# Sequence-boundary waits on the output stores and the projection banks, and the matmul order of the attention scores

A Trainium2 kernel in raw Bass, reviewed for correctness before it was run.

## The reference

~~~python
import numpy as np
import jax
import jax.numpy as jnp
def _softmax(x, axis=-1):
    return jax.nn.softmax(x, axis=axis)
def _gelu(x):
    return jax.nn.gelu(x, approximate=True)
def _silu(x):
    return jax.nn.silu(x)
def _sigmoid(x):
    return jax.nn.sigmoid(x)
def _layernorm(x, axis=-1, eps=1e-05):
    m = jnp.mean(x, axis=axis, keepdims=True)
    v = jnp.var(x, axis=axis, keepdims=True)
    return (x - m) / jnp.sqrt(v + eps)
def _scatter_add(tgt, idx, src, axis=0):
    return tgt.at[idx].add(src)
def _segment_sum(src, seg, n):
    return jax.ops.segment_sum(src, seg, n)
kernel_name = 'mk_seq_preln_d1_jaxref_r4_85541d'
def setup_inputs(seed: int=0):
    np.random.seed(seed)
    _w = jnp.asarray
    def _L0_attn_setup():
        import jax, jax.numpy as jnp
        import numpy as np
        B, T, D, H = (64, 128, 256, 256)
        key = jax.random.key(seed)
        k1, k2, k3 = jax.random.split(key, 3)
        scale = 0.02
        return {'x': jax.random.normal(k1, (B, T, D), dtype=jnp.float32), 'Wi': jax.random.normal(k2, (H, D), dtype=jnp.float32) * scale, 'bi': jnp.zeros((H,), dtype=jnp.float32), 'Wh': jax.random.normal(k3, (H, H), dtype=jnp.float32) * scale, 'bh': jnp.zeros((H,), dtype=jnp.float32)}
    _L0_attn_in = _L0_attn_setup()
    def _L0_ffn_setup():
        import jax, jax.numpy as jnp
        import numpy as np
        B, T, D = (4, 512, 256)
        H, DH, E, SEL = (8, 64, 5, 2)
        def _topk_mask(logits, k):
            _, idx = jax.lax.top_k(logits, k)
            return jnp.sum(jax.nn.one_hot(idx, logits.shape[-1], dtype=logits.dtype), axis=-2)
        key = jax.random.key(seed)
        ks = jax.random.split(key, 7)
        s = 0.02
        x = jax.random.normal(ks[0], (B, T, D), dtype=jnp.float32)
        Wq = jax.random.normal(ks[1], (D, H * DH), dtype=jnp.float32) * s
        Wk = jax.random.normal(ks[2], (D, H * DH), dtype=jnp.float32) * s
        Ws = jax.random.normal(ks[3], (D, H * E), dtype=jnp.float32) * s
        Wd = jax.random.normal(ks[4], (D, H * E), dtype=jnp.float32) * s
        Wv = jax.random.normal(ks[5], (E, D, DH), dtype=jnp.float32) * s
        Wo = jax.random.normal(ks[6], (E, DH, D), dtype=jnp.float32) * s
        return {'x': x, 'Wq': Wq, 'Wk': Wk, 'Ws': Ws, 'Wd': Wd, 'Wv': Wv, 'Wo': Wo}
    _L0_ffn_in = _L0_ffn_setup()
    _d = {'L0_attn_x': _L0_attn_in['x'], 'L0_attn_Wi': _L0_attn_in['Wi'], 'L0_attn_bi': _L0_attn_in['bi'], 'L0_attn_Wh': _L0_attn_in['Wh'], 'L0_attn_bh': _L0_attn_in['bh'], 'L0_ffn_Wq': _L0_ffn_in['Wq'], 'L0_ffn_Wk': _L0_ffn_in['Wk'], 'L0_ffn_Ws': _L0_ffn_in['Ws'], 'L0_ffn_Wd': _L0_ffn_in['Wd'], 'L0_ffn_Wv': _L0_ffn_in['Wv'], 'L0_ffn_Wo': _L0_ffn_in['Wo']}
    _x0 = _d['L0_attn_x']
    _d['L0_attn_x'] = jax.random.normal(jax.random.fold_in(jax.random.key(seed), 1), (2, 2048, 256), dtype=_x0.dtype)
    del _x0
    return _d
def reference(L0_attn_x, L0_attn_Wi, L0_attn_bi, L0_attn_Wh, L0_attn_bh, L0_ffn_Wq, L0_ffn_Wk, L0_ffn_Ws, L0_ffn_Wd, L0_ffn_Wv, L0_ffn_Wo):
    def _L0_attn_ref(x, Wi, bi, Wh, bh):
        import jax, jax.numpy as jnp
        import numpy as np
        B, T, D, H = (64, 128, 256, 256)
        xi = jnp.einsum('btd,hd->bth', x, Wi) + bi
        def step(h, xt):
            h_new = jnp.tanh(xt + h @ Wh.T + bh)
            return (h_new, h_new)
        h0 = jnp.zeros((x.shape[0], Wh.shape[0]), dtype=x.dtype)
        _, hs = jax.lax.scan(step, h0, jnp.swapaxes(xi, 0, 1))
        return jnp.swapaxes(hs, 0, 1)
    def _L0_ffn_ref(x, Wq, Wk, Ws, Wd, Wv, Wo):
        import jax, jax.numpy as jnp
        import numpy as np
        B, T, D = (4, 512, 256)
        H, DH, E, SEL = (8, 64, 5, 2)
        def _topk_mask(logits, k):
            _, idx = jax.lax.top_k(logits, k)
            return jnp.sum(jax.nn.one_hot(idx, logits.shape[-1], dtype=logits.dtype), axis=-2)
        e, d, dh = Wv.shape
        h = Wq.shape[1] // dh
        b, t, _ = x.shape
        scale = dh ** (-0.5)
        q = (x @ Wq).reshape(b, t, h, dh).transpose(0, 2, 1, 3)
        k = (x @ Wk).reshape(b, t, h, dh).transpose(0, 2, 1, 3)
        gl_v = (x @ Ws).reshape(b, t, h, e)
        wv = _topk_mask(gl_v, SEL) * jax.nn.sigmoid(gl_v)
        xv = jnp.einsum('btd,edk->btek', x, Wv)
        v = jnp.einsum('bthe,btek->bhtk', wv, xv)
        scores = jnp.einsum('bhid,bhjd->bhij', q * scale, k)
        probs = jax.nn.softmax(scores, axis=-1)
        attn = jnp.einsum('bhij,bhjd->bihd', probs, v)
        gl_o = (x @ Wd).reshape(b, t, h, e)
        mask_o = _topk_mask(gl_o, SEL)
        out = jnp.einsum('bthe,bthk,ekd->btd', mask_o, attn, Wo)
        return out
    x = L0_attn_x
    x = x + _L0_attn_ref(_layernorm(x, axis=-1), L0_attn_Wi, L0_attn_bi, L0_attn_Wh, L0_attn_bh)
    x = x + _L0_ffn_ref(_layernorm(x, axis=-1), L0_ffn_Wq, L0_ffn_Wk, L0_ffn_Ws, L0_ffn_Wd, L0_ffn_Wv, L0_ffn_Wo)
    return x
_drawn_inputs = setup_inputs
def setup_inputs(seed=0):
    import zlib
    import numpy as np
    out = dict(_drawn_inputs(seed))
    spreads = {'L0_attn_bi': (0.0, 0.1), 'L0_attn_bh': (0.0, 0.1)}
    factors = {'L0_ffn_Wq': 8.0,
     'L0_ffn_Wk': 8.0,
     'L0_ffn_Ws': 7.448,
     'L0_ffn_Wd': 5.795,
     'L0_ffn_Wv': 2.752,
     'L0_ffn_Wo': 2.773}
    for name, (base, spread) in spreads.items():
        noise = np.random.default_rng([zlib.crc32(name.encode()), seed]).standard_normal(out[name].shape)
        drawn = base * np.exp(spread * noise) if base else spread * noise
        out[name] = jnp.asarray(drawn.astype(out[name].dtype))
    for name, factor in factors.items():
        out[name] = (out[name] * factor).astype(out[name].dtype)
    return out
~~~

## The kernel before

This version passed the check below.

Parts that the change does not touch are left out, as marked.

~~~python
from contextlib import ExitStack
import concourse.bass as bass
from concourse import mybir
F32 = mybir.dt.float32
F32R = mybir.dt.float32r
I32 = mybir.dt.int32
ALU = mybir.AluOpType
ACT = mybir.ActivationFunctionType
AX = mybir.AxisListType
RMAX = bass.bass_isa.ReduceOp.max
P = 128
B, T, D = 2, 2048, 256
DC = D // P
H, DH, E, SEL = 8, 64, 5, 2
EPS = 1e-5
C = P // B
L = T // C
WARM = 16
TOLERANCE = 2.0 ** -21
JT = T // P
XV = E * DH
GL = 2 * H * E
PAIRS = H // 2
def build(nc, x, wi_t, wh_t, bi, bh, wq, wk, w_tok, wo, out):
    dram = {
        name: nc.dram_tensor(name, shape, F32, kind="Internal").ap()
# ... lines 27 to 32 left out
    with ExitStack() as ctx:
        ident = ctx.enter_context(nc.sbuf_tensor("ident", [P, P], F32))
        gates = ctx.enter_context(nc.sbuf_tensor("gates", [P, B * JT, 2 * H, E], F32))
        prepare(nc, dram, x, wi_t, wh_t, bi, bh, w_tok, ident, gates)
        attend(nc, dram, wq, wk, wo, ident, gates, out)
def rsqrt(v, link, y, var, tmp, tmp_bits, var_bits, y_bits):
    link(v.tensor_scalar(tmp_bits, var_bits, 1, None, ALU.logical_shift_right))
    link(v.tensor_scalar(y_bits, tmp_bits, -1.0, float(0x5F3759DF), ALU.mult, ALU.add))
    for _ in range(4):
# ... lines 42 to 45 left out
def prepare(nc, dram, x, wi_t, wh_t, bi, bh, w_tok, ident, gates):
    with ExitStack() as ctx:
        def sb(name, shape, dt=F32):
            return ctx.enter_context(nc.sbuf_tensor(name, shape, dt))
        def psum(name):
            return ctx.enter_context(nc.psum_tensor(name, [P, 512], F32))
        def sem(name):
            return ctx.enter_context(nc.semaphore(name))
# ... lines 54 to 90 left out
        G = L // 4
        GROUPS = [2, 3, 0, 1]
        PAIR_ORDER = [j for g in GROUPS for j in range(g * G // 2, (g + 1) * G // 2)]
# ... lines 94 to 100 left out
        def statistics(lo, n):
# ... lines 102 to 107 left out
            link(v.tensor_tensor(a, a, a, ALU.mult))
            link(v.tensor_scalar(mean[:, s], mean[:, s], 0.5, None, ALU.mult))
            link(v.tensor_scalar(b2, b2, 1.0 / D, EPS, ALU.mult, ALU.add))
            link(v.scalar_tensor_tensor(var[:, s], a, 0.25, b2, ALU.mult, ALU.add))
            rsqrt(v, link, rstd[:, s], var[:, s], a, a.bitcast(I32), var[:, s].bitcast(I32),
                  rstd[:, s].bitcast(I32))
        with nc.Block() as block:
# ... lines 115 to 152 left out
            def _(dve_eng):
# ... lines 154 to 189 left out
                v.tensor_reduce(worst[:, 0:1], diff[:].rearrange("p k b c -> p (k b c)"), AX.X, ALU.max,
                                apply_absolute_value=True).then_inc(mismatch, 1)
                dve_eng.wait_ge(reduced, 1)
                v.tensor_scalar(flag[:], worst[:, 1:2], TOLERANCE, None, ALU.is_gt).then_inc(flagged, 1)
                dve_eng.wait_ge(flagged, 1)
                again = v.value_load(flag[0:1, 0:1], min_val=0, max_val=1)
# ... lines 196 to 212 left out
                for d in range(1, E):
# ... lines 214 to 216 left out
                    link(v.tensor_tensor(rank[:, :, :, d:E], rank[:, :, :, d:E], gt, ALU.subtract))
                v.tensor_scalar(rank[:], rank[:], SEL - 0.5, None, ALU.is_lt).then_inc(compared, 1)
                dve_eng.wait_ge(compared, 1)
                v.tensor_copy(gates[:, :, H:2 * H, :], rank[:, :, H:2 * H, :])
                sig = logit[:, :, 0:H, :]
                dve_eng.wait_ge(exp_done, 1)
                link(v.tensor_scalar(sig, sig, 1.0, None, ALU.add))
                link(v.reciprocal(sig, sig))
                link(v.tensor_tensor(gates[:, :, 0:H, :], rank[:, :, 0:H, :], sig, ALU.mult))
            @block.tensor
            def _(pe):
# ... lines 228 to 234 left out
                def transposes1(lo, hi):
                    for n in range(lo, hi):
# ... lines 237 to 241 left out
                        transpose_pair(n, PAIR_ORDER[n], tp, tp1)
                def x_part(q, s, alone=False):
                    for m in range(DC):
                        for k in range(DC):
# ... lines 246 to 250 left out
                def h_part(parity, steps, slot):
                    for k in range(DC):
                        pe.wait_ge(h_ready, steps * 2 - 1 + k)
                        for m in range(DC):
                            last = nc.tensor.matmul(z[parity][m][:, 0:P], wh_sb[:, k, m * P:(m + 1) * P],
                                                    h_t[:, k, slot, :], start=False, stop=(k == DC - 1))
                            if k == DC - 1:
                                last.then_inc(z_ready, 1)
# ... lines 259 to 270 left out
                pe.wait_ge(tp1_act, L // 4)
                x_part(0, L - WARM, alone=True)
                x_part(1, L - WARM + 1)
                with pe.Fori(0, WARM // 2 - 1) as i:
# ... lines 275 to 368 left out
SCALE = DH ** -0.5
CH = 512
NCH = T // CH
ROWS = 2 * JT
UNITS = JT // 2
PBUF = 3
LAG_T = 2
LAG_AV = 6
AV_STEPS = JT // 4
HEAD = LAG_AV
FIRST_SLOTS = range(0, HEAD)
OWN_SLOTS = range(HEAD, ROWS)
NEXT_SLOTS = range(ROWS, ROWS + HEAD)
PROJECTED = [(0, True), (1, True), (2, True), (0, False), (1, False), (2, False), (3, False), (3, True)]
PROJ_SLOT = {9: 0, 17: 1, 25: 2}
FIRST_PROJECTED = [(c, q) for q in (False, True) for c in range(NCH)]
LAST_U = UNITS - 2
TURN = ([("e", 0), ("p", 3), ("e", 1), ("p", 4)]
# ... lines 387 to 390 left out
def transposes_in(slot):
    return None if slot < LAG_T or slot in (ROWS, ROWS + 1) else slot - LAG_T
def product_in(slot):
    if slot < HEAD or slot >= ROWS + 4:
        return None, None
    return (UNITS - 1, slot - ROWS) if slot >= ROWS else ((slot - HEAD) // 4, (slot - HEAD) % 4)
def output_in(slot):
# ... lines 398 to 400 left out
    if slot == ROWS + 4:
        return UNITS - 1
    return n // 4 if 0 <= n and slot < ROWS and n % 4 == 0 else None
def copier(t, g):
    two = t in (ROWS - 2, ROWS - 1) or product_in(t + LAG_T)[0] is None
    return "dve" if g == 1 or (g == 3 and two) else "act"
def buffer_of(r):
# ... lines 408 to 410 left out
class Ring:
    def __init__(self, slots, turn=(), projections=(), before=None):
        self.use, self.act, self.dve = {}, {}, {}
        self.before = before.totals() if before else (0, 0, 0)
        for n in projections:
            self.add(("p", n), True, True)
        for slot in slots:
            if slot == ROWS:
                for op in turn:
                    if op[0] == "t":
                        self.add(op, copier(*op[1:]) == "act", copier(*op[1:]) == "dve")
                    elif op[0] == "p":
                        self.add(op, True, True)
            if transposes_in(slot) is not None:
                for g in range(4):
                    who = copier(transposes_in(slot), g)
                    self.add(("t", transposes_in(slot), g), who == "act", who == "dve")
            if slot in PROJ_SLOT:
                self.add(("p", PROJ_SLOT[slot]), True, True)
            if output_in(slot) is not None:
                self.add(("o", output_in(slot)), False, True)
        self.key = {n: key for key, n in self.use.items()}
    def add(self, key, act, dve):
# ... lines 434 to 440 left out
def attend(nc, dram, wq, wk, wo, ident, gates, out):
    AHEAD = Ring(FIRST_SLOTS, projections=range(2 * NCH))
    BODY = Ring([*OWN_SLOTS, *NEXT_SLOTS], turn=TURN, before=AHEAD)
    A_USE, A_ACT, A_DVE = AHEAD.totals()
    N_USE, N_ACT, N_DVE = BODY.totals()
    assert A_USE % 2 == 0 and N_USE % 2 == 0
    with ExitStack() as ctx:
        def sb(name, shape, dt=F32):
            return ctx.enter_context(nc.sbuf_tensor(name, shape, dt))
        def psum(name, n):
            return ctx.enter_context(nc.psum_tensor(name, [P, n], F32))
        def sem(name):
            return ctx.enter_context(nc.semaphore(name))
        xc = sb("xc", [P, NCH, DC, CH])
        w_pair = sb("w_pair", [P, DC, 2, P])
        q_s = sb("q_s", [P, 2, T], F32R)
        k_s = sb("k_s", [P, 2, 2, T], F32R)
        q_low = sb("q_low", [P, 2, CH], F32R)
        probs = sb("probs", [P, PBUF, T])
        probs_t = sb("probs_t", [P, 2, JT, 2, 2 * P])
# ... lines 461 to 472 left out
        wo_sb = sb("wo_sb", [P, 3, D])
        s_ps = [psum(f"s_ps{c}", 2 * CH) for c in range(2)]
        ring = [psum(f"ring{p}", CH) for p in range(2)]
        av = [psum(f"av{p}", CH) for p in range(2)]
        acc_t = q_low[:].bitcast(F32).rearrange("p a n -> p (a n)")[:, 0:2 * 3 * P].rearrange(
            "p (a c n) -> p a c n", a=2, c=3)
# ... lines 479 to 486 left out
        gated, acc_zero = sem("gated"), sem("acc_zero")
        x1_in, projected, finished, out_in = sem("x1_in"), sem("projected"), sem("finished"), sem("out_in")
        class Counts:
            def __init__(self, eng, ring_no, b=None, hp=None):
                self.eng, self.ring, self.b = eng, ring_no, b
                self.p = None if b is None else b * PAIRS + hp
            def wait(self, semaphore, n, per_pair, per_seq=0, before=0):
                v = n + before
                if self.p is not None:
                    v = self.p * per_pair + v
                    if per_seq:
                        v = v + self.b * per_seq
                self.eng.wait_ge(semaphore, v)
            def used(self, key):
                self.wait(used, self.ring.use[key] + 1, N_USE, JT, self.ring.before[0])
# ... lines 502 to 513 left out
        with nc.Block() as block:
            @block.sync
            def _(sp):
                def load_weights(head_pair):
                    for n, w in enumerate((wk, wq)):
                        sp.dma_start(w_pair[:, :, n, :],
                                     w.rearrange("(k p) n -> p k n", p=P)[:, :, bass.ds(head_pair * P, P)]
                                     ).then_inc(w_in, 16)
                def load_chunk(seq, c):
                    sp.dma_start(xc[:, c], dram["x2t_dram"][:, :, bass.ds(seq, 1), c * CH:(c + 1) * CH]
                                 .rearrange("p k o n -> p k (o n)")).then_inc(x_in[c], 16)
                def load_values(seq, n):
                    sp.dma_start(xv_c[:, n % 2],
                                 dram["xv_dram"][bass.ds(seq, 1), 2 * n:2 * n + 2]
                                 .rearrange("o j p (e k) -> p (o j) e k", e=E)).then_inc(xv_in[n % 2], 16)
                def other_halves(projection):
                    c, is_query = projection
                    top, bottom = slice(0, DH), slice(DH, P)
                    if is_query:
                        cs = slice(c * CH, (c + 1) * CH)
                        for h, to, of in ((0, bottom, top), (1, top, bottom)):
                            sp.dma_start(q_s[to, h, cs].bitcast(F32), q_low[of, c % 2, :].bitcast(F32)
                                         ).then_inc(q_in[c], 16)
                    elif c % 2:
                        cs = slice((c - 1) * CH, (c + 1) * CH)
                        for h, to, of in ((0, bottom, top), (1, top, bottom)):
                            sp.dma_start(k_s[to, :, h, cs].bitcast(F32), k_s[of, :, h, cs].bitcast(F32)
                                         ).then_inc(k_in[c // 2], 16)
                load_weights(0)
                load_chunk(0, 0)
                for n in range(2):
                    load_values(0, n)
                for c in range(1, NCH):
                    load_chunk(0, c)
                sp.dma_start(wo_sb[:, 0:2, :], wo[0:2 * P].rearrange("(c p) d -> p c d", p=P)).then_inc(wo_in, 16)
                sp.dma_start(wo_sb[0:DH, 2, :], wo[2 * P:XV]).then_inc(wo_in, 16)
                for n in range(2, UNITS):
                    for m in range(*((0, 4) if n == 2 else (n + 1, n + 2) if n < 7 else (0, 0))):
                        sp.wait_ge(dve_out, m + 1)
                        other_halves(FIRST_PROJECTED[m])
                    sp.wait_ge(v_mixed, n - 1)
                    load_values(0, n)
                sp.wait_ge(v_mixed, UNITS)
                sp.dma_start(v_sb[:], v_next[:]).then_inc(v_in, 16)
                with sp.Fori(0, B) as b:
                    with sp.Fori(0, PAIRS) as hp:
                        c = Counts(sp, BODY, b, hp)
                        following = (b * PAIRS + hp + 1) % (B * PAIRS)
                        seq, pair = sp.snap(following // PAIRS), sp.snap(following % PAIRS)
                        for n in range(UNITS):
                            c.wait(v_mixed, n - 1, UNITS, 0, UNITS)
                            load_values(seq, n)
                            if n == 1:
                                load_weights(pair)
                                for chunk in range(NCH):
                                    load_chunk(seq, chunk)
                            if n in (4, 6, 7):
                                m = {4: 0, 6: 1, 7: 2}[n]
                                c.dve_copied(("p", m))
                                other_halves(PROJECTED[m])
                        for m in range(3, 2 * NCH):
                            c.dve_copied(("p", m))
                            other_halves(PROJECTED[m])
                        c.wait(v_mixed, UNITS, UNITS, 0, UNITS)
                        c.wait(av_done, UNITS, UNITS)
                        sp.dma_start(v_sb[:], v_next[:]).then_inc(v_in, 16)
                    for n in range(2):
                        sp.dma_start(last[:, 8 * n:8 * n + 8, :],
                                     dram["x1_dram"][bass.ds(b, 1), n * T // 2:(n + 1) * T // 2]
                                     .rearrange("o (j p) d -> p (o j) d", p=P)).then_inc(x1_in, 16)
                    rows = out.rearrange("b (c s) d -> b s c d", s=L)[bass.ds(b, 1)]
                    for j in range(JT):
                        sp.wait_ge(finished, b * JT + (j + 1))
                        for s2 in range(2):
                            sp.dma_start(rows[0, 2 * j + s2], last[s2 * C:(s2 + 1) * C, j, :]).then_inc(out_in, 16)
                    sp.wait_ge(out_in, b * (32 * JT) + 32 * JT)
            @block.gpsimd
            def _(pool):
                g = nc.gpsimd
                def weigh(n, link):
                    for h in range(2):
                        g_w = gate_v[:, 2 * n:2 * n + 2, h, :].unsqueeze(3).to_broadcast([P, 2, E, DH])
                        link(g.tensor_tensor(mixed[:], xv_c[:, n % 2], g_w, ALU.mult))
                        to = v_next[:, 2 * n:2 * n + 2, h, :]
                        for e in range(1, E):
                            left = mixed[:, :, 0, :] if e == 1 else to
                            ins = g.tensor_tensor(to, left, mixed[:, :, e, :], ALU.add)
                            if h == 0 or e < E - 1:
                                link(ins)
                    ins.then_inc(v_mixed, 1)
                def mix(u, link):
                    for i in range(2):
                        j = 2 * u + i
                        link(g.tensor_tensor(mixed[:], o_rows[:, u % 2, i].unsqueeze(2).to_broadcast([P, 2, E, DH]),
                                             gate_o[:, j].unsqueeze(3).to_broadcast([P, 2, E, DH]), ALU.mult))
                        link(g.tensor_tensor(acc[:, j], acc[:, j], mixed[:, 0], ALU.add))
                        ins = g.tensor_tensor(acc[:, j], acc[:, j], mixed[:, 1], ALU.add)
                        if i == 0:
                            link(ins)
                    ins.then_inc(gated, 1)
                total = [0]
                def link0(ins):
                    total[0] += 1
                    ins.then_inc(pool_chain, 1)
                    pool.wait_ge(pool_chain, total[0])
                g.memset(mixed[:], 0.0).then_inc(gated, 2)
                pool.wait_ge(gated, 2)
                link0(g.tensor_copy(gate_v[:], gates[:, 0:JT, 0:2, :]))
                for n in range(UNITS):
                    pool.wait_ge(xv_in[n % 2], 16 * (n // 2 + 1))
                    weigh(n, link0)
                    pool.wait_ge(v_mixed, n + 1)
                before = total[0]
                LINKS = 2 + 9 * UNITS + 5 * UNITS
                with pool.Fori(0, B) as b:
                    with pool.Fori(0, PAIRS) as hp:
                        c = Counts(pool, BODY, b, hp)
                        following = (b * PAIRS + hp + 1) % (B * PAIRS)
                        seq, pair = pool.snap(following // PAIRS), pool.snap(following % PAIRS)
                        done = [0]
                        def link(ins):
                            done[0] += 1
                            ins.then_inc(pool_chain, 1)
                            c.wait(pool_chain, done[0], LINKS, 0, before)
                        link(g.tensor_copy(gate_o[:], gates[:, bass.ds(b * JT, JT),
                                                            bass.ds(hp * 2 + H, 2), :]))
                        link(g.tensor_copy(gate_v[:], gates[:, bass.ds(seq * JT, JT),
                                                            bass.ds(pair * 2, 2), :]))
                        c.wait(v_in, 16, 16)
# ... lines 643 to 655 left out
            @block.vector
            def _(eng):
                v = nc.vector
                def low_parts(projection, src):
                    c, is_query = projection
                    cs = slice(c * CH, (c + 1) * CH)
                    for h in range(2):
                        ps = slice(h * DH, (h + 1) * DH)
                        upper = q_s[ps, h, cs] if is_query else k_s[ps, 0, h, cs]
                        to = q_low[ps, c % 2, :] if is_query else k_s[ps, 1, h, cs]
                        ins = v.tensor_tensor(to, src[ps, :], upper.bitcast(F32), ALU.subtract)
                    ins.then_inc(dve_out, 1)
                def scores_out(c, r, c2):
                    c.wait(scored, 2 * r + c2 + 1, 2 * ROWS)
                    if c2 == 0 and r >= PBUF and ("t", former_row(r), 3) in c.ring.use:
                        c.used(("t", former_row(r), 3))
                    if c2 == 1:
                        c.wait(s_out, 2 * r + 1, 2 * ROWS)
                    v.tensor_scalar(probs[:, buffer_of(r), c2 * T // 2:(c2 + 1) * T // 2], s_ps[c2][:],
                                    -SCALE, least[:, r % ROWS, 0:1] if c2 else None, ALU.mult, ALU.min,
                                    accum_out=least[:, r % ROWS, c2:c2 + 1]).then_inc(s_out, 1)
                def transposed_out(c, t, g):
                    c.used(("t", t, g))
# ... lines 679 to 709 left out
                def one_slot(c, slot):
                    t = transposes_in(slot)
                    scores_out(c, slot, 0)
                    if t is not None:
                        transposed_out(c, t, 1)
                    scores_out(c, slot, 1)
                    if t is not None and copier(t, 3) == "dve":
                        transposed_out(c, t, 3)
                    if slot in PROJ_SLOT:
                        projection_out(c, PROJ_SLOT[slot])
                    if output_in(slot) is not None:
                        rows_out(c, output_in(slot))
                c = Counts(eng, AHEAD)
                for n in range(2 * NCH):
                    eng.wait_ge(act_out, n + 1)
                    if n >= NCH + 2:
                        eng.wait_ge(q_in[n - NCH - 2], 32)
                    low_parts(FIRST_PROJECTED[n], ring[n % 2])
                for slot in FIRST_SLOTS:
                    one_slot(c, slot)
                with eng.Fori(0, B) as b:
                    eng.wait_ge(used, b * (PAIRS * N_USE + JT) + A_USE)
                    v.memset(acc[:], 0.0).then_inc(acc_zero, 1)
                    with eng.Fori(0, PAIRS) as hp:
                        c = Counts(eng, BODY, b, hp)
                        for slot in OWN_SLOTS:
                            one_slot(c, slot)
                        turn(c)
                        for slot in NEXT_SLOTS:
                            one_slot(c, slot)
                    eng.wait_ge(x1_in, b * 32 + 32)
                    for j in range(JT):
                        eng.wait_ge(projected, b * JT + (j + 1))
                        v.tensor_tensor(last[:, j, :], av[j % 2][:, 0:D], last[:, j, :], ALU.add
                                        ).then_inc(finished, 1)
            @block.tensor
            def _(pe):
                mm = nc.tensor.matmul
                def project(projection, bank):
                    c, is_query = projection
                    for k in range(DC):
                        ins = mm(bank[:], w_pair[:, k, int(is_query), :], xc[:, c, k, :], start=(k == 0),
                                 stop=(k == DC - 1))
                    ins.then_inc(used, 1)
                def bank_of(c, key):
                    n = c.ring.use[key]
                    if n >= 2:
                        c.copied(c.ring.key[n - 2])
                    elif n == 0:
                        c.wait(act_out, 0, N_ACT, JT, A_ACT)
                        c.wait(dve_out, -1, N_DVE, 0, A_DVE)
                    else:
                        c.wait(dve_out, 0, N_DVE, 0, A_DVE)
                    return ring[n % 2]
                def scores(c, r, c2):
                    h, i = r % 2, r % ROWS // 2
                    pairs = 1 + r // ROWS
                    if r % 8 == 0 and c2 == 0:
                        c.wait(q_in[r % ROWS // 8], 32 * pairs, 32)
                    if r >= 1:
                        c.wait(s_out, 2 * (r - 1) + c2 + 1, 2 * ROWS)
                    if r % ROWS == 0:
                        c.wait(k_in[c2], 32 * pairs, 32)
                    for part in range(2):
                        for n in range(2 * c2, 2 * c2 + 2):
                            ins = mm(s_ps[c2][:, (n % 2) * CH:(n % 2 + 1) * CH], q_s[:, h, i * P:(i + 1) * P],
                                     k_s[:, part, h, n * CH:(n + 1) * CH], start=(part == 0), stop=(part == 1))
                    ins.then_inc(scored, 1)
                def transposes(c, t, g):
                    to = bank_of(c, ("t", t, g))
                    c.wait(exp_out, t + 1, ROWS)
                    for n in range(4):
                        ins = nc.tensor.transpose(to[:, n * P:(n + 1) * P],
                                                  probs[:, buffer_of(t), (4 * g + n) * P:(4 * g + n + 1) * P],
                                                  ident[:])
                    ins.then_inc(used, 1)
                def product(c, u, part, half):
                    if part == 0 and half == 0:
                        if u == 0:
                            c.wait(act_out, 0, N_ACT, JT, A_ACT)
                            c.wait(dve_out, 0, N_DVE, 0, A_DVE)
                            c.wait(v_in, 16, 16)
                        else:
                            c.row_copied(4 * u + 3)
                        if u >= 2:
                            c.wait(av_out, u - 1, UNITS)
                    for j in range(part * AV_STEPS + half * 2, part * AV_STEPS + half * 2 + 2):
                        for h in range(2):
                            ins = mm(av[u % 2][h * DH:(h + 1) * DH, 0:2 * P], v_sb[:, j, h, :],
                                     probs_t[:, u % 2, j, h, :], start=(j == 0), stop=(j == JT - 1))
                    if part == 3 and half == 1:
                        ins.then_inc(av_done, 1)
                def projection(c, n):
                    bank = bank_of(c, ("p", n))
                    if n == 0:
                        c.wait(w_in, 64, 32)
                    c.wait(x_in[PROJECTED[n][0]], 32, 16)
                    project(PROJECTED[n], bank)
                def output(c, u):
                    bank = bank_of(c, ("o", u))
                    c.wait(av_out, u + 1, UNITS)
                    for i in range(2):
                        ins = nc.tensor.transpose(bank[:, i * P:(i + 1) * P],
                                                  o_t[:, u % 2, i * P:(i + 1) * P], ident[:])
                    ins.then_inc(used, 1)
                def turn(c):
                    for op in TURN:
                        if op[0] == "p":
                            projection(c, op[1])
                        elif op[0] == "t":
                            transposes(c, *op[1:])
                        elif op[0] == "av":
                            product(c, LAST_U, *op[1:])
                def one_slot(c, slot):
                    t = transposes_in(slot)
                    u, part = product_in(slot)
                    scores(c, slot, 0)
                    if t is not None:
                        transposes(c, t, 0)
                    if u is not None:
                        product(c, u, part, 0)
                    if t is not None:
                        transposes(c, t, 1)
                    scores(c, slot, 1)
                    if t is not None:
                        transposes(c, t, 2)
                    if u is not None:
                        product(c, u, part, 1)
                    if t is not None:
                        transposes(c, t, 3)
                    if slot in PROJ_SLOT:
                        projection(c, PROJ_SLOT[slot])
                    if output_in(slot) is not None:
                        output(c, output_in(slot))
                pe.wait_ge(w_in, 32)
                for n in range(2 * NCH):
                    if n < NCH:
                        pe.wait_ge(x_in[n], 16)
                    if n >= 2:
                        pe.wait_ge(dve_out, n - 1)
                    project(FIRST_PROJECTED[n], ring[n % 2])
                c = Counts(pe, AHEAD)
                for slot in FIRST_SLOTS:
                    one_slot(c, slot)
                with pe.Fori(0, B) as b:
                    with pe.Fori(0, PAIRS) as hp:
                        c = Counts(pe, BODY, b, hp)
                        for slot in OWN_SLOTS:
                            one_slot(c, slot)
                        turn(c)
                        for slot in NEXT_SLOTS:
                            one_slot(c, slot)
                    pe.wait_ge(wo_in, 32)
                    pe.wait_ge(dve_out, b * (PAIRS * N_DVE) + (PAIRS * N_DVE + A_DVE))
                    pe.wait_ge(act_out, b * (PAIRS * N_ACT + JT) + (PAIRS * N_ACT + A_ACT))
                    for j in range(JT + 1):
                        if j < JT:
                            pe.wait_ge(gated, b * (PAIRS * UNITS) + ((PAIRS - 1) * UNITS + 2 + j // 2 + 1))
                            if j >= 2:
                                pe.wait_ge(act_out, b * (PAIRS * N_ACT + JT) + (PAIRS * N_ACT + A_ACT + j - 1))
                            a = acc[:, j].rearrange("p e d -> p (e d)")
                            for k in range(3):
                                w = P if k < 2 else DH
                                ins = nc.tensor.transpose(ring[j % 2][0:w, k * P:(k + 1) * P],
                                                          a[:, k * P:k * P + w], ident[:])
                            ins.then_inc(used, 1)
                        if j >= 1:
                            i = j - 1
                            pe.wait_ge(act_out, b * (PAIRS * N_ACT + JT) + (PAIRS * N_ACT + A_ACT + i + 1))
                            if i >= 2:
                                pe.wait_ge(finished, b * JT + (i - 1))
                            for k in range(3):
                                w = P if k < 2 else DH
                                ins = mm(av[i % 2][:, 0:D], acc_t[0:w, i % 2, k, :], wo_sb[0:w, k, :],
                                         start=(k == 0), stop=(k == 2))
                            ins.then_inc(projected, 1)
                    pe.wait_ge(finished, b * JT + JT)
            @block.scalar
            def _(act):
                a = nc.scalar.activation
                def upper_parts(projection, src):
                    c, is_query = projection
                    cs = slice(c * CH, (c + 1) * CH)
                    for h in range(2):
                        ps = slice(h * DH, (h + 1) * DH)
                        ins = a(q_s[ps, h, cs] if is_query else k_s[ps, 0, h, cs], src[ps, :], ACT.Copy)
                    ins.then_inc(act_out, 1)
                def exponentials(c, r, half):
                    if half == 0:
                        c.wait(s_out, 2 * r + 2, 2 * ROWS)
                    x = probs[:, buffer_of(r), half * T // 2:(half + 1) * T // 2]
                    ins = a(x, x, ACT.Exp, bias=least[:, r % ROWS, 1:2], scale=-1.0,
                            accum_out=sums[:, r % ROWS, half:half + 1])
                    if half:
                        ins.then_inc(exp_out, 1)
                def transposed_out(c, t, g):
                    c.used(("t", t, g))
                    u = t // 4
                    if u >= 2:
                        c.wait(av_done, u - 1, UNITS)
                    a(probs_t[:, u % 2, 4 * g:4 * g + 4, t % 2, (t // 2 % 2) * P:(t // 2 % 2 + 1) * P],
                      ring[c.ring.use["t", t, g] % 2][:].rearrange("p (j n) -> p j n", n=P), ACT.Copy
                      ).then_inc(act_out, 1)
                def projection_out(c, n):
                    c.used(("p", n))
                    upper_parts(PROJECTED[n], ring[c.ring.use["p", n] % 2])
                def turn(c):
                    for op in TURN:
                        if op[0] == "e":
                            exponentials(c, ROWS - 1, op[1])
                        elif op[0] == "p":
                            projection_out(c, op[1])
                        elif op[0] == "t" and copier(*op[1:]) == "act":
                            transposed_out(c, *op[1:])
                def one_slot(c, slot):
                    r, t = slot - 1, transposes_in(slot)
                    new_row = slot not in (0, ROWS)
                    if new_row:
                        exponentials(c, r, 0)
                    if t is not None:
                        transposed_out(c, t, 0)
                    if new_row:
                        exponentials(c, r, 1)
                    if output_in(slot) is not None:
                        u = output_in(slot)
                        c.wait(av_done, u + 1, UNITS)
                        if u >= 2:
                            c.used(("o", u - 2))
                        a(o_t[:, u % 2, :], av[u % 2][:, 0:2 * P], ACT.Copy).then_inc(av_out, 1)
                    if t is not None:
                        transposed_out(c, t, 2)
                        if copier(t, 3) == "act":
# ... lines 942 to 966 left out
_INS = ["x", "wi_t", "wh_t", "bi", "bh", "wq", "wk", "w_tok", "wo"]
def kernel(L0_attn_x, L0_attn_Wi, L0_attn_bi, L0_attn_Wh, L0_attn_bh, L0_ffn_Wq, L0_ffn_Wk, L0_ffn_Ws,
# ... lines 969 to 984 left out
    arrays = {k: np.ascontiguousarray(v) for k, v in arrays.items()}
    nc = bacc.Bacc("TRN2", target_bir_lowering=False, num_devices=1, dynamic_dma_scratch_size=1024)
    args = [nc.dram_tensor(k, arrays[k].shape, mybir.dt.from_np(arrays[k].dtype), kind="ExternalInput").ap()
            for k in _INS]
    out = nc.dram_tensor("out", [B, T, D], F32, kind="ExternalOutput").ap()
# ... lines 990 to 993 left out
~~~

## The change

The change lets work flow across the boundary between the two sequences. Sync no longer stops at the end of a sequence for its output stores. It waits for them only before the next chunk loads overwrite that memory. TensorE likewise waits for VectorE's last reads of the `av` banks only when the next sequence's first value product is about to write them. The score matmuls now finish the upper and lower part of one 512-column block before starting the next.

~~~diff
--- before.py
+++ after.py
@@ -564,8 +564,9 @@
                             c.wait(v_mixed, n - 1, UNITS, 0, UNITS)
                             load_values(seq, n)
                             if n == 1:
                                 load_weights(pair)
+                                sp.wait_ge(out_in, b * (32 * JT))
                                 for chunk in range(NCH):
                                     load_chunk(seq, chunk)
                             if n in (4, 6, 7):
                                 m = {4: 0, 6: 1, 7: 2}[n]
@@ -585,9 +586,8 @@
                     for j in range(JT):
                         sp.wait_ge(finished, b * JT + (j + 1))
                         for s2 in range(2):
                             sp.dma_start(rows[0, 2 * j + s2], last[s2 * C:(s2 + 1) * C, j, :]).then_inc(out_in, 16)
-                    sp.wait_ge(out_in, b * (32 * JT) + 32 * JT)
             @block.gpsimd
             def _(pool):
                 g = nc.gpsimd
                 def weigh(n, link):
@@ -769,12 +769,13 @@
                     if r >= 1:
                         c.wait(s_out, 2 * (r - 1) + c2 + 1, 2 * ROWS)
                     if r % ROWS == 0:
                         c.wait(k_in[c2], 32 * pairs, 32)
-                    for part in range(2):
-                        for n in range(2 * c2, 2 * c2 + 2):
-                            ins = mm(s_ps[c2][:, (n % 2) * CH:(n % 2 + 1) * CH], q_s[:, h, i * P:(i + 1) * P],
-                                     k_s[:, part, h, n * CH:(n + 1) * CH], start=(part == 0), stop=(part == 1))
+                    for n in range(2 * c2, 2 * c2 + 2):
+                        to = s_ps[c2][:, (n % 2) * CH:(n % 2 + 1) * CH]
+                        q = q_s[:, h, i * P:(i + 1) * P]
+                        mm(to, q, k_s[:, 0, h, n * CH:(n + 1) * CH], start=True, stop=False)
+                        ins = mm(to, q, k_s[:, 1, h, n * CH:(n + 1) * CH], start=False, stop=True)
                     ins.then_inc(scored, 1)
                 def transposes(c, t, g):
                     to = bank_of(c, ("t", t, g))
                     c.wait(exp_out, t + 1, ROWS)
@@ -788,8 +789,10 @@
                         if u == 0:
                             c.wait(act_out, 0, N_ACT, JT, A_ACT)
                             c.wait(dve_out, 0, N_DVE, 0, A_DVE)
                             c.wait(v_in, 16, 16)
+                            if c.b is not None:
+                                c.eng.wait_ge(finished, c.b * JT)
                         else:
                             c.row_copied(4 * u + 3)
                         if u >= 2:
                             c.wait(av_out, u - 1, UNITS)
@@ -882,9 +885,8 @@
                                 w = P if k < 2 else DH
                                 ins = mm(av[i % 2][:, 0:D], acc_t[0:w, i % 2, k, :], wo_sb[0:w, k, :],
                                          start=(k == 0), stop=(k == 2))
                             ins.then_inc(projected, 1)
-                    pe.wait_ge(finished, b * JT + JT)
             @block.scalar
             def _(act):
                 a = nc.scalar.activation
                 def upper_parts(projection, src):
~~~

## The check

The check is the build for the chip, then a run in the instruction-level simulator with its race detector on. The run must end, and the outputs must be finite and agree with the reference within bounds. The ways it can end:

A. it passes
B. a data race: two accesses to the same memory (SBUF, PSUM or DRAM) that nothing orders, a PSUM bank conflict among them
C. a semaphore race: a wait that different increments can meet, or an increment or clear that is not ordered with a wait and can change what the wait sees
D. deadlock or hang: instructions wait on each other for ever, whether the build finds the cycle, the simulator stops, or the run times out
E. NaN or inf turns up in an output or on the way
F. wrong values: finite, but they differ from the reference by more than the check allows
G. a read of memory that was never written or still holds another tile's data, or an access out of bounds
H. the build refuses the kernel: no space, an operand or instruction that the hardware rules do not allow, or a check of the builder such as low-precision accumulation
I. the chip stops the program with an error

## The review, before the run

**`av` banks, the riskiest reuse.** In a sequence's tail TensorE writes `av[i % 2]`. VectorE reads it in `v.tensor_tensor(last[:, j, :], av[j % 2][:, 0:D], ...)` and increments `finished` once per j, so 16 times per sequence.
- Inside the tail TensorE waits only up to `finished` = 16b + 14, so the reads of j = 14 and 15 may still be running when it leaves the loop.
- The next writer of `av` is `product` with u = 0, part 0, half 0, in slot 6 (`HEAD`). It now waits `c.eng.wait_ge(finished, c.b * JT)`, which is 16 in sequence 1: every read of sequence 0.
- u = 1 follows in program order. `product_in` gives nothing below `HEAD`, and slots 32 to 35 give u = 7, so no `av` write precedes this wait.
- In the ahead pass `c.b` is None and no product runs.

**What TensorE may do earlier.** Before that product it can issue only `scores(c, 6, 0)` and `transposes(c, 4, 0)`.
- The scores wait for `s_out` of row 5, which VectorE passed in `NEXT_SLOTS`.
- The transpose is ring use 0. `bank_of` waits for `act_out` including `b * JT`, hence all 16 tail copies. The tail's own start already waited for every `dve_out`.
- The ring banks are therefore free without the old `finished` wait.

**`acc_t`, the view of `q_low`.** VectorE's next write to `q_low` follows its own 16 `projected` waits, so TensorE has finished reading `acc_t`.

**`acc`.** The memset waits for `used` at `b * (PAIRS * N_USE + JT) + A_USE`, which covers the tail transposes. Neither `acc_t` nor `acc` depended on the removed wait.

**`last` and `xc`.** The definition of `last` is left out. It needs 16 × 256 floats per partition, exactly the size of `xc`, and the tensor sizes leave little room for a separate buffer, so it is very likely a view of `xc`.
- Output stores read `last`; `load_chunk` overwrites it.
- Each sequence issues 32 stores of 16, a total of 512. `sp.wait_ge(out_in, b * (32 * JT))` requires 512 in sequence 1, when exactly 512 have been issued. No partial mix of stores can satisfy it.
- `load_values` and `load_weights`, issued before the wait, touch `xv_c` and `w_pair`.
- The x1 load into `last` in sequence 1 comes later on the same queue than that wait. If `last` were separate storage, it would still be ordered.
- VectorE's writes to `last` are ordered by Sync's `finished` waits.

**Deadlock.** `finished` needs only `projected` and `x1_in`, both issued before TensorE reaches the new wait. `out_in` needs only stores already issued. Both thresholds are 0 in sequence 0, and repeating them for later head pairs is harmless.

**End of kernel, the least trusted place.** No engine now waits for sequence 1's 32 output stores.
- If the simulator stopped with the engines, or a semaphore clear raced with these increments, E, F or C would follow.
- The old version already left one DMA increment without a visible wait. `v_in` reaches 16 + 8 × 16 = 144, while the last visible waits ask for 128.
- That version passed, so an unwaited completion at the end appears to be accepted. The stores have been issued and should be carried out when the run drains. On a chip this is weaker practice than an explicit wait.

**Scores.** Each `s_ps[c]` covers two banks and `n % 2` selects one.
- For each bank the order is still upper with `start=True`, then lower with `start=False, stop=True`.
- The Trainium skill's PSUM page says a first matmul clears written bits across its whole bank. The two column blocks are in different banks, so neither group disturbs the other.
- The last instruction still increments `scored`, and TensorE completes matmuls in order. Summation order per element is unchanged.

**Build.** Shapes, dtypes and operands are unchanged. `c.b * JT` and `b * (32 * JT)` are forms of register expression already used. PSUM stays at eight banks.

Chances: A 87%, B 4%, C 3%, D 1%, E 2%, F 1%, G 1%, H 1%, I 0%.

Forecast: A.

## The result

The version failed with a semaphore race.

~~~text
SemaphoreRace: The program ends on core 0 but no engine of the core is ordered after these semaphore increments. Wait for each on core 0 before the program ends (a plain Pool drain also waits for Pool's own DMAs):
  semaphore $165 out_in: SP (I-3018) (incremented it to 528), SP (I-3023) (incremented it to 544), SP (I-3031) (incremented it to 560), 28 more, and last SP (I-3218) (incremented it to 1024)
~~~

## The repair

A later version passed the same check. Against the failing version:

~~~diff
--- before.py
+++ after.py
@@ -566,33 +566,34 @@
                             if n == 1:
                                 load_weights(pair)
                                 sp.wait_ge(out_in, b * (32 * JT))
                                 for chunk in range(NCH):
                                     load_chunk(seq, chunk)
                             if n in (4, 6, 7):
                                 m = {4: 0, 6: 1, 7: 2}[n]
                                 c.dve_copied(("p", m))
                                 other_halves(PROJECTED[m])
-                        for m in range(3, 2 * NCH):
+                        for m in (4, 6, 7):
                             c.dve_copied(("p", m))
                             other_halves(PROJECTED[m])
                         c.wait(v_mixed, UNITS, UNITS, 0, UNITS)
                         c.wait(av_done, UNITS, UNITS)
                         sp.dma_start(v_sb[:], v_next[:]).then_inc(v_in, 16)
                     for n in range(2):
                         sp.dma_start(last[:, 8 * n:8 * n + 8, :],
                                      dram["x1_dram"][bass.ds(b, 1), n * T // 2:(n + 1) * T // 2]
                                      .rearrange("o (j p) d -> p (o j) d", p=P)).then_inc(x1_in, 16)
                     rows = out.rearrange("b (c s) d -> b s c d", s=L)[bass.ds(b, 1)]
                     for j in range(JT):
                         sp.wait_ge(finished, b * JT + (j + 1))
                         for s2 in range(2):
                             sp.dma_start(rows[0, 2 * j + s2], last[s2 * C:(s2 + 1) * C, j, :]).then_inc(out_in, 16)
+                sp.wait_ge(out_in, 32 * JT * B)
             @block.gpsimd
             def _(pool):
                 g = nc.gpsimd
                 def weigh(n, link):
                     for h in range(2):
                         g_w = gate_v[:, 2 * n:2 * n + 2, h, :].unsqueeze(3).to_broadcast([P, 2, E, DH])
                         link(g.tensor_tensor(mixed[:], xv_c[:, n % 2], g_w, ALU.mult))
                         to = v_next[:, 2 * n:2 * n + 2, h, :]
                         for e in range(1, E):
~~~

## Which parts matter

Each of these was run through the same check:

- only the part of the repair at lines 575 to 575 (from `for m in range(3, 2 * NCH):`) of the failing version: failed with a semaphore race, as before
- only the part of the repair at lines 590 to 590 (from `@block.gpsimd`) of the failing version: passed the check

## Why

The fault is a wait that was removed from Sync and not replaced at the end of the program. The old version ended each trip of the sequence loop with `sp.wait_ge(out_in, b * (32 * JT) + 32 * JT)`. The change deleted that line and added `sp.wait_ge(out_in, b * (32 * JT))` before the chunk loads inside the head-pair loop.

The arithmetic is as follows. `JT` is 16, and each j issues two stores, each with `.then_inc(out_in, 16)`. One sequence therefore makes 32 stores and raises `out_in` by 512. In trip b = 0 the new wait asks for 0, and the stores then bring the semaphore to 512. In trip b = 1 the new wait asks for 512, so it covers every store of sequence 0. The 32 stores of sequence 1 come after it in Sync's order and raise `out_in` from 528, in steps of 16, to 1024.

There is no third trip to ask for 1024. The highest value any printed line waits for is 512. In the old version the last trip asked for 512 + 512 = 1024.

The tool's message fits this exactly. It lists increments to 528, 544 and 560, "28 more", and the last one to 1024, which is 32 in all. These are the stores of sequence 1, and none of sequence 0 is listed. The complaint is that the program ends while "no engine of the core is ordered after these semaphore increments". It is not that some wait was met by the wrong increment.

The repair adds `sp.wait_ge(out_in, 32 * JT * B)` after the sequence loop. Its threshold is 32 × 16 × 2 = 1024, the total of all 64 stores, so Sync does not finish until each has signalled. This cures the fault: it waits for the actual completions, and it keeps the overlap at the boundary because it sits outside the loop. The runs of parts decide it. This line alone passed the check.

The other part of the repair, `for m in (4, 6, 7):`, has nothing to do with the fault; alone it failed as before. It drops m = 3 and m = 5. These are `(0, False)` and `(2, False)` in `PROJECTED`, for which `other_halves` issues no DMA, so only the two `dve_copied` waits disappear from each head pair.

The passing run with only the final wait kept the rest of the change: the moved `finished` wait before `product`, the reordered score matmuls and the `out_in` wait before `load_chunk`. The check therefore found nothing wrong in those.

The evidence does not settle why `v_in` is absent from the message. By the printed lines it reaches 144, while the last printed waits ask for 128. Part of the GpSimd block after `c.wait(v_in, 16, 16)` is left out and may hold the missing wait.

## On a chip

It could do harm: the last sequence's output stores may still be in flight when all engine programs have finished, so rows of `out` could be read before they land. The Trainium skill's DMA page says that only the full completion increment shows that data has landed. Nothing shown says whether the end of a run on the chip waits for outstanding DMAs by itself, so actual harm is not established (not run).

## The review in hindsight

The review found the cause and called it the place of least trust: "No engine now waits for sequence 1's 32 output stores." It even listed C as one possible outcome, then gave C 3% and forecast A.

The step that went wrong is "That version passed, so an unwaited completion at the end appears to be accepted." It rested on `v_in`, of which the review itself could say only that there was no "visible wait". With parts of the GpSimd and ScalarE blocks left out, a missing visible wait shows nothing about what the checker tolerates. "The stores have been issued and should be carried out when the run drains" was likewise assumed, with no line behind it.

The printed code gave firmer evidence. In its last trip the deleted line asked for exactly 1024, the final value of `out_in`. The change took away the only printed wait that covered those 32 increments. That was a concrete loss, and it should have outweighed an analogy from an incomplete listing.

The other conclusions, on `av`, the ring banks and the score order, agree with the passing run that added only the final wait.

## What to carry to other kernels

When a wait for DMA increments at the end of a loop trip becomes a wait on the previous trip's work, the last trip loses its wait, so add one after the loop for the full total unless another wait covers it. For each DMA semaphore, compare the final value after all trips with the highest value any engine waits for. This check rejects DMA increments that no engine is ordered after at program end, even when no later instruction reuses the memory. Do not infer that such a gap is tolerated from another semaphore whose waits may lie in code that is not shown.
